# A change to a kernel

A Trainium2 kernel in raw Bass for eight cores. Each change is traced through the code before it is run; then its result is given, and at the end why.

## The inputs

From the reference program:

~~~python
kernel_name = 'mk_prb_d2_jaxref_r8_879a21'
~~~

The reference program's inputs, by name, type and shape, before any split over the cores:

~~~text
L0_attn_inputs: float32 [4, 512, 512]
L0_attn_conv_w: float32 [3, 512, 384]
L0_attn_conv_b: float32 [384]
L0_attn_wq: float32 [128, 16, 64]
L0_attn_bq: float32 [16, 64]
L0_attn_wk: float32 [128, 16, 64]
L0_attn_bk: float32 [16, 64]
L0_attn_wv: float32 [128, 16, 64]
L0_attn_bv: float32 [16, 64]
L0_attn_wo: float32 [16, 64, 128]
L0_attn_bo: float32 [128]
L0_attn_proj_w: float32 [128, 512]
L0_attn_proj_b: float32 [512]
L0_ffn_W_base: float32 [512, 512]
L0_ffn_b_base: float32 [512]
L0_ffn_W_router: float32 [8, 512]
L0_ffn_A_stack: float32 [8, 16, 512]
L0_ffn_B_stack: float32 [8, 512, 16]
L1_attn_wq: float32 [512, 512]
L1_attn_bq: float32 [512]
L1_attn_wk: float32 [512, 512]
L1_attn_bk: float32 [512]
L1_attn_wv: float32 [512, 512]
L1_attn_bv: float32 [512]
L1_attn_wl: float32 [512, 512]
L1_attn_bl: float32 [512]
L1_ffn_qweight_gu: uint32 [64, 2752]
L1_ffn_qzeros_gu: uint32 [4, 344]
L1_ffn_scales_gu: float32 [4, 2752]
L1_ffn_g_idx_gu: int32 [512]
L1_ffn_qweight_down: uint32 [172, 512]
L1_ffn_qzeros_down: uint32 [10, 64]
L1_ffn_scales_down: float32 [10, 512]
L1_ffn_g_idx_down: int32 [1376]
~~~

## The kernel

This version passes the check below. Parts that the changes do not touch are left out, as marked.

~~~python
import math
from contextlib import ExitStack
import concourse.bass as bass
from concourse import mybir
F32 = mybir.dt.float32
BF16 = mybir.dt.bfloat16
U32 = mybir.dt.uint32
U16 = mybir.dt.uint16
U8 = mybir.dt.uint8
I32 = mybir.dt.int32
ALU = mybir.AluOpType
ACT = mybir.ActivationFunctionType
AX_X = mybir.AxisListType.X
P = 128
CORES = 8
BATCH, SEQ, D = 4, 512, 512
L = BATCH * SEQ // CORES
HALVES = SEQ // L
NT = L // P
KD = D // P
EPS = 1e-5
TAPS = 3
# ... lines 23 to 26 left out
HG = 4
# ... lines 28 to 30 left out
ORDER = tuple((hg, b) for first in range(0, NHG - 2) for hg, b in ((first, 0), (first, 1))) + tuple((hg, b) for b in range(NBLK) for hg in range(NHG - 2, NHG))
# ... lines 32 to 50 left out
H1, DH1 = 32, 16
N_W1 = 3 * KD * D
STAGE = 92 * 1024
KEYS_AT = 32768 + 4096 + 4096 + 16384
QPARTS = (0, 0, 0, 1, 1, 2)
KPARTS = (0, 1, 2, 0, 1, 0)
KS = len(QPARTS) * DH1
HPT = P // DH1
NQ = D // P
NQK = 2 * NQ
TPG = 4
NG = P // TPG
NCH = NT
HB = NG // 2
OB = 4
OA = NG // OB
INTER = 1376
FT = -(-INTER // P)
NPACK = 8
G_GU, G_D = D // P, INTER // P
GU_COLS = 2 * FT * P
GU_ROW = GU_COLS + GU_COLS // NPACK
D_ROW = D + D // NPACK
N_INDEX = KD + FT
C_SHIFT, C_LOW, C_ONES, C_GROUP, C_WRAPPED, N_CONTROL = N_INDEX, N_INDEX + 1, N_INDEX + 2, N_INDEX + 3, N_INDEX + 4, N_INDEX + 5
B_CONV, B_Q, B_K, B_V, B_O, B_Q1, B_K1 = 0, 3, 11, 19, 27, 28, 32
# ... lines 77 to 86 stand in the diff
SIZE = {F32: 4, BF16: 2, U32: 4, I32: 4}
SBUF_FIRST = 16512
class Sbuf:
    def __init__(self, nc):
        self.nc, self.next = nc, SBUF_FIRST
    def __call__(self, name, shape, dt, offset):
        return self.nc.alloc_sbuf_tensor_at(name, shape, dt, offset=offset)
    def bytes_of(self, shape, dt):
        return -(-math.prod(shape[1:]) * SIZE[dt] // 32) * 32
    def small(self, name, shape, dt=F32):
        t = self(name, shape, dt, self.next)
        self.next += self.bytes_of(shape, dt)
        return t
    def room(self, size):
        first = self.next
        self.next += size
        return first
    def row(self, offset, shapes):
        made = []
        for name, shape, dt in shapes:
            made.append(self(name, shape, dt, offset))
            offset += self.bytes_of(shape, dt)
        return made
def layer0(nc, ctx, at, ps, x, w_conv_in, w_rest_in, bias_f, proj_b, base_b, ident, ident_bf, causal, iota8,
           w1_in, gu_packed_in, gu_table, gu_zeros, index_rows, d_packed_in, d_table, index_in, keep):
    x1, idf, w_conv, xin, w1, gu, idx, w1_loaded, w, dpk, sh, bf = (keep[n] for n in "x1 idf w_conv xin w1 gu idx w1_loaded w_rest dpk sh bf".split())
    def sem(name):
        return ctx.enter_context(nc.semaphore(name))
    sb = at.small
    pk, zt = at.row(at.stage + KEYS_AT, (("pk", [P, KD, GU_COLS // 4], U32), ("zt", [P, 2, GU_COLS // 4], U32)))
    xT, conv, kh, prob, probT, qh, vh, a, har, hT, brow = at.row(at.stage, (
        ("xT", [P, KD, LC], F32), ("conv", [P, 3, L], F32), ("kh", [P, NPAIR, 2, L], F32), ("prob", [P, 3, HG * P], F32),
        ("probT", [P, 2, HG * P], F32), ("qh", [P, NPAIR, L], F32), ("vh", [P, NBLK, H0 * DH0], F32), ("a", [P, L], F32),
        ("har", [P, NT, AR], F32), ("hT", [P, L], F32), ("brow", [P, D], F32)))
    o, brow2, neg = at.row(at.stage + KEYS_AT + 6 * GU_COLS, (("o", [P, NPAIR, L], F32), ("brow2", [P, D], F32), ("neg", [P, HG * P], BF16)))
    tab, = at.row(at.stage + 4 * (KD * LC + 3 * L + 2 * NPAIR * L), (("tab", [P, GU_COLS // 2], F32),))
    ir, near, same, chosen = at.row(at.stage + 4 * (KD * LC + 3 * L + 2 * NPAIR * L + 3 * HG * P + 2 * HG * P + NPAIR * L), (
        ("ir", [P, P], I32), ("near", [P, P], F32), ("same", [P, P], F32), ("chosen", [P, P], F32)))
    idb = sb("idb", [P, P], BF16)
    io8 = sb("io8", [P, NT * NE])
# ... lines 127 to 130 left out
    sums = sb("sums", [P, 3, HG])
# ... lines 132 to 137 left out
    rmx = sb("rmx", [P, NT])
    rp = sb("rp", [P, NT, NE])
    rs = sb("rs", [P, NT])
    top = sb("top", [P, NT, 8])
    topi = sb("topi", [P, NT, 8], U32)
    topf = sb("topf", [P, NT, 8])
    wsel = sb("wsel", [P, NT, 2])
    eq = sb("eq", [P, 2, NT, NE])
    comb = sb("comb", [P, NT, NE])
    MM, SC, PT, AV, BASE = 0, 2, 4, 5, 6
    CONV = (MM, MM + 1, BASE)
    XT = SC
# ... lines 150 to 158 left out
    index_chain, index_ready, gu_nib, gu_z_turned, gu_z_split, gu_sum = (
        sem(n) for n in "index_chain index_ready gu_nib gu_z_turned gu_z_split gu_sum".split())
# ... lines 161 to 177 left out
    SELECTED = 2
    GROUPS = ((0, 512), (512, 1024), (1024, GU_COLS // 2))
    CHOICE = ((XT, XT + 1, XT + 2, XT + 3), (MM, MM + 1, BASE, BASE + 1), (XT, XT + 1, XT + 2, XT + 3))
# ... lines 181 to 188 left out
    gi, shift_gu, low, ones = sh[:, 0:N_INDEX], *(sh[:, n:n + 1].bitcast(U32) for n in (C_SHIFT, C_LOW, C_ONES))
# ... lines 190 to 192 left out
    def gu_turned(dve, k):
        z = gu[:, k, GU_COLS:GU_ROW].bitcast(U32)
        dve.wait_ge(gu_in[k], 16)
        dve.tensor_scalar(z, z, ones, None, ALU.bitwise_xor).then_inc(gu_z_turned, 1)
    def gu_split(dve, k):
        zv = gu[:, k, GU_COLS:GU_ROW].bitcast(U32).rearrange("p (b n) -> p b n", b=2 * FT)
# ... lines 199 to 204 left out
    def gu_summed(dve, k):
# ... lines 206 to 208 left out
        dve.tensor_tensor(v, v, zt[:, k % 2, :].bitcast(U16), ALU.add).then_inc(gu_sum, 1)
    def gu_scaled(dve, k, half):
        c = slice(half * GU_COLS // 2, (half + 1) * GU_COLS // 2)
# ... lines 212 to 215 left out
        dve.scalar_tensor_tensor(v, pk[:, k, :].bitcast(U8)[:, c], 16.0, v, ALU.subtract, ALU.mult).then_inc(gu_made, 1)
    keep["gu_steps"] = (gu_nibbles, gu_turned, gu_split, gu_summed, gu_scaled)
    def mm_bank(use, hg=0):
        n = {"q": 3 * hg + (hg > 0), "k": 3 * hg + 1 + (hg > 0), "v": 3 * hg + 2 + (hg > 0), "ar": 3, "hT": 3 * NHG + 1, "wo": 3 * NHG + 2}[use]
        return MM + n % 2
    def tile_rows(t):
        return min(P, LC - t * P)
    def on_sync(sp):
# ... lines 224 to 229 left out
        sp.dma_start(idf[:], ident).then_inc(ident_in, 16)
        sp.dma_start(w_conv[:, 0:CONV_LOAD], w_conv_in[:, 0:CONV_LOAD]).then_inc(conv_in[0], 16)
        for n in range(1, N_CONV_LOADS):
            c = slice(n * CONV_LOAD, (n + 1) * CONV_LOAD)
            sp.dma_start(w_conv[:, c], w_conv_in[:, c]).then_inc(conv_in[n], 16)
            packed(n - 1)
        sp.dma_start(bf[:], bias_f).then_inc(const_in, 16)
# ... lines 237 to 239 left out
        def rest(n):
            c = slice(*REST_LOADS[n])
# ... lines 242 to 250 left out
        for n in range(3):
            c = slice(n * KD * D, (n + 1) * KD * D)
            sp.dma_start(w1[:, c], w1_in[:, c]).then_inc(w1_loaded[n], 16)
# ... lines 254 to 257 left out
    def on_pool(pool):
# ... lines 259 to 263 left out
        def gather(k):
            first, table = (GU_COLS, gu_zeros) if k < SELECTED else (0, gu_table)
            pool.indirect_dma_start(gu[:, k, first:GU_ROW], None, table, bass.IndirectOffsetOnAxis(idx[:, k:k + 1], 0)).then_inc(gu_in[k], 16)
# ... lines 267 to 272 left out
        for n, c in enumerate((slice(0, 1), slice(1, NTC))):
# ... lines 274 to 281 left out
        for s in range(STEPS):
            pool.wait_ge(rsum_ready, s + 1)
            pv = prob[:, s % 3, :].rearrange("p (h k) -> p h k", h=HG)
            pool.tensor_tensor(pv, pv, spread(rsum[:, s % 3, :], P), ALU.mult).then_inc(prob_ready, 1)
            if s == S_RESIDUAL:
                pool.wait_ge(brow_in, 32)
                pool.tensor_tensor(brow[:], brow[:], brow2[:], ALU.add).then_inc(brow_ready, 1)
                pool.wait_ge(brow_ready, 1)
                pool.wait_ge(res_in, 16)
            if S_RESIDUAL <= s < S_RESIDUAL + NT:
                t = s - S_RESIDUAL
                pool.tensor_tensor(x1[:, t, :], x1[:, t, :], brow[:], ALU.add).then_inc(res_ready, 1)
# ... lines 294 to 307 left out
    def on_act(act):
        def spread_out(n):
            first, end = GROUPS[n]
            for r in range(KD):
                c = r % 2 * GU_COLS // 2
                act.wait_ge(group_full, KD * n + r + 1)
                act.activation(gu[:, r // 2, c + first:c + end], ps[:, CHOICE[n][r], 0:end - first], ACT.Copy).then_inc(group_out, 1)
        def bias(col, r=slice(0, P)):
            return bf[r, col:col + 1]
        def queries(hg):
            act.wait_ge(q_full, hg + 1)
            for hp in range(2):
                act.activation(qh[:, 2 * hg + hp, :], ps[:, mm_bank("q", hg), hp * L:(hp + 1) * L], ACT.Identity,
                               bias=bias(B_Q + 2 * hg + hp)).then_inc(q_ready, 1)
        def even_keys(hg):
            act.wait_ge(k_full, hg + 1)
            r = slice(0, DH0)
            for hp in range(2):
                act.activation(kh[r, 2 * hg + hp, 0, :], ps[r, mm_bank("k", hg), hp * L:(hp + 1) * L], ACT.Identity,
                               bias=bias(B_K + 2 * hg + hp, r)).then_inc(k_even_ready, 1)
        def exps(s):
# ... lines 329 to 331 left out
            for h in range(HG):
                e = act.activation(prob[:, s % 3, h * P:(h + 1) * P], ps[:, SC + s % 2, h * P:(h + 1) * P], ACT.Exp,
                                   bias=nmx[:, s % 3, h:h + 1], scale=DH0 ** -0.5, accum_out=sums[:, s % 3, h:h + 1])
            e.then_inc(exp_done, 1)
        def outputs(s):
            hg, b = ORDER[s]
            act.wait_ge(av_done, s + 1)
            c = slice(0, L) if s < PAIRED else slice(b * P, (b + 1) * P)
            for hp in range(2):
                act.activation(o[:, 2 * hg + hp, c], ps[:, AV, hp * L + c.start:hp * L + c.stop], ACT.Identity,
                               bias=bias(B_V + 2 * hg + hp)).then_inc(o_ready, 1)
# ... lines 343 to 347 left out
        def projected(t):
            act.wait_ge(wo_done, t + 1)
            act.activation(a[:, t * P:(t + 1) * P], ps[:, mm_bank("wo"), t * P:(t + 1) * P], ACT.Identity, bias=bias(B_O)).then_inc(a_ready, 1)
        for k in range(0, KD, 2):
            act.wait_ge(xt_done, k + 1)
            act.activation(xT[:, k, :], ps[:, XT + k, 0:LC], ACT.Copy).then_inc(xT_act, 1)
        spread_out(2)
        act.wait_ge(const_in, 16 * N_CONST)
        for m in range(3):
            act.wait_ge(conv_full, m + 1)
            act.activation(conv[:, m, :], ps[:, CONV[m], 0:L], ACT.Identity, bias=bias(B_CONV + m)).then_inc(conv_ready, 1)
# ... lines 359 to 362 left out
        act.activation(har[:], ps[:, mm_bank("ar"), 0:NT * AR].rearrange("p (t n) -> p t n", t=NT), ACT.Copy).then_inc(har_ready, 1)
        queries(1)
        even_keys(1)
        for s in range(STEPS + 3):
# ... lines 367 to 374 left out
            if s == S_ADAPTERS:
                act.wait_ge(hT_full, 1)
                act.activation(hT[:], ps[:, mm_bank("hT"), 0:L], ACT.Copy).then_inc(hT_ready, 1)
# ... lines 378 to 384 left out
    def on_dve(dve):
        def norm():
# ... lines 387 to 393 left out
            def guarded(first, end, n):
                dve.wait_ge(mv_done, end)
                dve.tensor_scalar(veps[:, first:end], mv[:, first:end, 1], EPS, None, ALU.add).then_inc(ve_ready, 1)
# ... lines 397 to 405 left out
            for t in range(NTC):
                v = xin[0:tile_rows(t), t, :]
                dve.wait_ge(rstd_ready, min(t, 1) + 1)
                dve.tensor_scalar(v, v, mv[0:tile_rows(t), t, 0:1], rstd[0:tile_rows(t), t:t + 1], ALU.subtract, ALU.mult).then_inc(xn_ready, 1)
        def choose():
# ... lines 411 to 419 left out
            dve.scalar_tensor_tensor(chosen[:], near[:], wrapped, same[:], ALU.is_equal, ALU.add).then_inc(choice_chain, 1)
# ... lines 421 to 435 left out
        def odd_keys(hg):
            dve.wait_ge(k_full, hg + 1)
            r = slice(DH0, P)
            for hp in range(2):
                dve.tensor_scalar(kh[r, 2 * hg + hp, 1, :], ps[r, mm_bank("k", hg), hp * L:(hp + 1) * L],
                                  bf[r, B_K + 2 * hg + hp:B_K + 2 * hg + hp + 1], None, ALU.add).then_inc(k_odd_ready, 1)
# ... lines 442 to 471 left out
        def router_combine():
# ... lines 473 to 476 left out
            for j in range(2):
                e = dve.tensor_tensor(eq[:, j, :, :], eq[:, j, :, :], spread(wsel[:, :, j], NE), ALU.mult)
            chain(12, e)
            chain(R_STEPS, dve.tensor_tensor(comb[:], eq[:, 0, :, :], eq[:, 1, :, :], ALU.add))
        def router_weigh():
            for t in range(NT):
                hv = har[:, t, 0:ER].rearrange("p (e r) -> p e r", e=NE)
                dve.scalar_tensor_tensor(hv, hv, LORA_SCALE, spread(comb[:, t, :], RANK), ALU.mult, ALU.mult).then_inc(comb_ready, 1)
        ROUTER = (router_shift, router_probs, router_top, router_share, router_combine, router_weigh)
        def maxes(s):
            dve.wait_ge(sc_full, s + 1)
            dve.tensor_reduce(mx[:, s % 3, :], ps[:, SC + s % 2, :].rearrange("p (h k) -> p h k", h=HG), AX_X, ALU.max).then_inc(mx_ready, 1)
# ... lines 489 to 491 left out
            dve.tensor_scalar(nmx[:, s % 3, :], mx[:, s % 3, :], -DH0 ** -0.5, None, ALU.mult).then_inc(nmx_ready, 1)
        def recips(s):
# ... lines 494 to 496 left out
            dve.reciprocal(rsum[:, s % 3, :], sums[:, s % 3, :]).then_inc(rsum_ready, 1)
# ... lines 498 to 502 left out
        def tile_sum(t):
            dve.wait_ge(base_full, t + 1)
            dve.wait_ge(res_ready, NT)
            dve.tensor_tensor(x1[:, t, :], ps[:, BASE + t, :], x1[:, t, :], ALU.add).then_inc(x1_ready, 1)
            dve.wait_ge(x1_ready, t + 1)
            dve.bn_stats(keep["stats1"][:, t, :], x1[:, t, :]).then_inc(st1_done, 1)
        def tile_moments(t):
# ... lines 510 to 513 left out
            dve.tensor_scalar(keep["veps1"][:, t:t + 1], keep["mv1"][:, t, 1:2], EPS, None, ALU.add).then_inc(keep["ve1_ready"], 1)
# ... lines 515 to 518 left out
        for k in range(1, KD, 2):
            dve.wait_ge(xt_done, k + 1)
            dve.tensor_copy(xT[:, k, :], ps[:, XT + k, 0:LC]).then_inc(xT_dve, 1)
# ... lines 522 to 538 left out
        for s in range(STEPS + 3):
# ... lines 540 to 553 left out
            if s in S_ROUTER:
                ROUTER[S_ROUTER.index(s)]()
    def on_pe(pe):
        def transposes_in():
            for t in range(NTC):
                pe.wait_ge(xn_ready, t + 1)
                for k in range(KD):
                    r = tile_rows(t)
                    last = pe.transpose(ps[:, XT + k, t * P:t * P + r], xin[0:r, t, k * P:(k + 1) * P], idf[0:r, 0:r])
                    if t == NTC - 1:
                        last.then_inc(xt_done, 1)
        def scales_chosen(n):
            first, end = GROUPS[n]
            for r in range(KD):
                own = slice(P // KD * r, P // KD * r + G_GU)
                pe.matmul(ps[:, CHOICE[n][r], 0:end - first], chosen[own, :], tab[own, first:end], start=True, stop=True).then_inc(group_full, 1)
        def convolution():
            for j in range(TAPS):
                for k in range(KD):
# ... lines 573 to 580 left out
                    first, end = j + k == 0, j == TAPS - 1 and k == KD - 1
                    for m in range(3):
                        last = pe.matmul(ps[:, CONV[m], 0:L], w_conv[:, c + m * W:c + (m + 1) * W], xT[:, k, j:j + L], start=first, stop=end)
# ... lines 584 to 624 left out
        def tokens(t):
            return slice(1 + t * P, 1 + (t + 1) * P)
        def project_ar():
# ... lines 628 to 630 left out
            for t in range(NT):
                for k in range(KD):
                    last = pe.matmul(ps[:, mm_bank("ar"), t * AR:(t + 1) * AR], xT[:, k, tokens(t)], w[:, R_AR + k * AR:R_AR + (k + 1) * AR],
                                     start=(k == 0), stop=(k == KD - 1))
            last.then_inc(ar_full, 1)
        def base(t):
            pe.wait_ge(rest_in[4], 16)
            for k in range(KD):
                last = pe.matmul(ps[:, BASE + t, :], xT[:, k, tokens(t)], w[:, R_BASE + k * D:R_BASE + (k + 1) * D], start=(k == 0), stop=False, skip_group_check=True)
            if t == NT - 1:
                last.then_inc(base_read, 1)
        def scores(s):
# ... lines 643 to 649 left out
            bank = ps[:, SC + s % 2, :]
            pe.matmul(bank, idb[:], neg[:], start=True, stop=False, skip_group_check=True)
            for hp in range(2):
                last = pe.matmul(bank[:, hp * 2 * P:(hp + 1) * 2 * P], qh[:, 2 * hg + hp, b * P:(b + 1) * P],
                                 kh[:, 2 * hg + hp, :, b * P:(b + 1) * P], start=False, stop=(hp == 1), skip_group_check=True)
            last.then_inc(sc_full, 1)
        def transposes(s):
# ... lines 657 to 659 left out
            for h in range(HG):
                last = pe.transpose(ps[:, PT, h * P:(h + 1) * P], prob[:, s % 3, h * P:(h + 1) * P], idf[:])
            last.then_inc(tr_full, 1)
        def weighted(s):
# ... lines 664 to 671 left out
            for h in range(HG):
                r, c = DH0 * (h % 2), h // 2 * L + b * P
                last = pe.matmul(ps[r:r + DH0, AV, c:c + P], vh[:, b, (hg * HG + h) * DH0:(hg * HG + h + 1) * DH0],
                                 probT[:, s % 2, h * P:(h + 1) * P], start=True, stop=True, skip_group_check=True)
            last.then_inc(av_done, 1)
        def out_proj(hg, c, evacuated):
# ... lines 678 to 681 left out
            for hp in range(2):
                n = 2 * hg + hp
                last = pe.matmul(ps[:, mm_bank("wo"), c], w[:, R_WO + n * W:R_WO + (n + 1) * W], o[:, n, c], start=(n == 0), stop=(n == NPAIR - 1), skip_group_check=True)
            if hg == NHG - 1:
                last.then_inc(wo_done, 1)
        def added(t):
            pe.wait_ge(a_ready, t + 1)
            pe.matmul(ps[:, BASE + t, :], a[:, t * P:(t + 1) * P], w[:, R_PROJ:R_PROJ + D], start=False, stop=True, skip_group_check=True).then_inc(base_full, 1)
        def adapters(t):
            pe.wait_ge(hT_ready, 1)
            pe.wait_ge(rest_in[6], 16)
            pe.matmul(ps[:, BASE + t, :], hT[:, t * P:(t + 1) * P], w[:, R_B:R_B + D], start=False, stop=False, skip_group_check=True)
        def adapters_turned():
            pe.wait_ge(comb_ready, NT)
            pe.wait_ge(k_even_ready, 2 * NHG)
            pe.wait_ge(k_odd_ready, 2 * NHG)
            for t in range(NT):
                last = pe.transpose(ps[:, mm_bank("hT"), t * P:(t + 1) * P], har[:, t, 0:ER], idf[:])
# ... lines 700 to 716 left out
        for s in range(STEPS + 3):
# ... lines 718 to 724 left out
            if s in S_BASE:
                base(S_BASE.index(s))
            if s == S_ADAPTERS:
                adapters_turned()
                out_proj(0, slice(0, L), NBLK)
            if s == STEPS:
                out_proj(1, slice(0, L), PAIRED)
            if s == STEPS + 1:
                for t in range(NT):
                    adapters(t)
                out_proj(NHG - 2, slice(0, P), PAIRED + 2)
                out_proj(NHG - 1, slice(0, P), PAIRED + 4)
# ... lines 737 to 739 left out
            if s == STEPS + 2:
                out_proj(NHG - 2, slice(P, L), PAIRED + 6)
            if 3 <= s:
                weighted(s - 3)
        out_proj(NHG - 1, slice(P, L), PAIRED + 8)
        added(1)
    return on_sync, on_pool, on_act, on_dve, on_pe
def layer1(nc, ctx, at, ps, bias_f, bv1, d_table, qk_dram, out, keep):
    x1, idf, w1, gu, d, idx, mv, w1_loaded, dpk, sh, bf = (keep[n] for n in "x1 idf w1 gu d idx mv1 w1_loaded dpk sh bf".split())
    def sem(name):
        return ctx.enter_context(nc.semaphore(name))
    sb = at.small
    NH = 4
    third = 4 * KD * D
# ... lines 754 to 765 stand in the diff
    mx, sm, rs = at.row(at.stage + 32768 + 4096, (("mx1", [P, NCH, NG], F32), ("sm1", [P, NCH, NG], F32), ("rs1", [P, NCH, NG], F32)))
# ... lines 767 to 798 stand in the diff
            sp.wait_ge(s_["lo_ready"], u + 1)
            sp.dma_start(qk_dram[u // NQ, u % NQ].rearrange("w p t -> p w t"), qk3[:, u, :, :]).then_inc(qk_out[u // NQ], 16)
            if u % NQ == NQ - 1:
                n, dst, parts = ((0, qb, QPARTS), (1, kb, KPARTS))[u // NQ]
                sp.wait_ge(qk_out[n], 16 * NQ)
                for place, part in enumerate(parts):
                    src = bass.AP(qk_dram.tensor, (n * NQ * 3 + part) * P * L, [[HPT * L, DH1], [3 * P * L, NQ], [1, HPT * L]])
                    own = dst[place:KS:len(parts), :, :].rearrange("p (u h) t -> p u (h t)", h=HPT)
                    sp.dma_start(own, src).then_inc(qk_in, 16)
        for t in range(NT):
            sp.wait_ge(s_["y_done"], t + 1)
            sp.dma_start(out[t * P:(t + 1) * P, :], x1[:, t, :]).then_inc(out_out, 16)
        sp.wait_ge(out_out, 16 * NT)
    def on_pool(pool):
        def gather(n):
            pool.indirect_dma_start(d[:, n, :], None, d_table, bass.IndirectOffsetOnAxis(idx[:, KD + n:KD + n + 1], 0)).then_inc(d_in, 16)
# ... lines 815 to 908 stand in the diff
            dve.wait_ge(keep["rstd_ready1"], t + 1)
            dve.tensor_scalar(xn[:, t, :].rearrange("p (b r) -> p b r", b=NPACK), x1[:, t, :].rearrange("p (r b) -> p b r", b=NPACK),
                              mv[:, t, 0:1], rstd[:, t:t + 1], ALU.subtract, ALU.mult).then_inc(s_["xn_ready1"], 1)
        def rest(u):
# ... lines 913 to 933 stand in the diff
                g = slice(hf * HB, (hf + 1) * HB)
                v = ps[:, SC + hf, :].rearrange("p (g t) -> p g t", t=H1)
                dve.tensor_reduce(mx[:, c, g], v, AX_X, ALU.max).then_inc(s_["mx_ready1"], 1)
            for hf in range(2):
                g = slice(hf * HB, (hf + 1) * HB)
                v = ps[:, SC + hf, :].rearrange("p (g t) -> p g t", t=H1)
                dve.wait_ge(s_["mx_ready1"], 2 * c + 2)
                dve.tensor_tensor(S[:, c, g, :], v, spread(mx[:, c, g], H1), ALU.subtract).then_inc(s_["sub_ready"], 1)
        def sums(c):
            dve.wait_ge(s_["exp_ready"], c + 1)
            dve.tensor_reduce(sm[:, c, :], S[:, c, :, :], AX_X, ALU.add).then_inc(s_["sum_ready"], 1)
            dve.wait_ge(s_["sum_ready"], c + 1)
            dve.reciprocal(rs[:, c, :], sm[:, c, :]).then_inc(s_["rs_ready"], 1)
# ... lines 947 to 966 stand in the diff
            dve.tensor_scalar(v, v, shift, low, ALU.logical_shift_right, ALU.bitwise_and).then_inc(s_["d_nib"], 1)
        def d_prepared():
            dve.wait_ge(d_in, 16 * FT)
            z, half = d[:, :, D:D_ROW].bitcast(U32), D // NPACK
            dve.tensor_scalar(z, z, ones, None, ALU.bitwise_xor).then_inc(s_["d_z_turned"], 1)
            dve.wait_ge(s_["d_z_turned"], 1)
            dve.wait_ge(s_["lo_ready"], NQK)
            dve.tensor_scalar(dzt[:, :, 0:half], z, low, None, ALU.bitwise_and).then_inc(s_["d_z_split"], 1)
        def d_summed():
            z, half = d[:, :, D:D_ROW].bitcast(U32), D // NPACK
# ... lines 977 to 979 left out
            v = dpk[:].rearrange("p n c -> p (n c)").bitcast(U16)
            dve.tensor_tensor(v, v, dzt[:].rearrange("p n c -> p (n c)").bitcast(U16), ALU.add).then_inc(s_["d_sum"], 1)
        def d_scaled(n):
            dve.wait_ge(s_["d_sum"], 1)
            v = d[:, n, 0:D]
            dve.scalar_tensor_tensor(v, dpk[:, n, :].bitcast(U8), 16.0, v, ALU.subtract, ALU.mult).then_inc(s_["d_made"], 1)
        def gated(m):
            b = m % 2
            dve.wait_ge(s_["th_done"], m + 1)
            dve.scalar_tensor_tensor(gs[:, b, :], th[:, b, :], 1.0, ps[:, MM + b, 0:L], ALU.add, ALU.mult).then_inc(s_["gs_done"], 1)
# ... lines 990 to 996 stand in the diff
        tile_moments(1)
        norm(1)
        nibbles, turned, split, summed, scaled = keep["gu_steps"]
        for k in LATE:
            nibbles(dve, k)
            turned(dve, k)
            split(dve, k)
            summed(dve, k)
# ... lines 1005 to 1012 stand in the diff
                value_rows(0)
        value_rows(1)
        gated(0)
# ... lines 1016 to 1023 stand in the diff
                gated(m)
            for f, c in before.get(m, ()):
                f(c)
            if 2 < m + 1 < FT:
                d_scaled(m + 1)
            for f, c in after.get(m, ()):
                f(c)
        for t in range(NT):
            dve.wait_ge(s_["down_done"], FT + t)
            dve.wait_ge(s_["x1c_ready"], NCH)
            v = x1[:, t, :].rearrange("p (i b) -> p b i", b=2)
            dve.scalar_tensor_tensor(v, ps[:, ACC + t, :].rearrange("p (b i) -> p b i", b=2), 0.5, v, ALU.mult, ALU.add).then_inc(s_["y_done"], 1)
    def on_pe(pe):
        def transposes_in(c):
            pe.wait_ge(s_["xn_ready1"], c + 1)
            for k in range(KD):
                last = pe.transpose(ps[:, XT[c][k // 2], k % 2 * P:(k % 2 + 1) * P], xn[:, c, k * P:(k + 1) * P], idf[:])
# ... lines 1041 to 1059 stand in the diff
            for k in range(KD):
                n = (2 * KD + k) * D
                last = pe.matmul(ps[:, V[c], :], xT[:, k, c * P:(c + 1) * P], w1[:, n:n + D], start=(k == 0), stop=(k == KD - 1))
            last.then_inc(s_["v_full1"], 1)
        def scores(c):
            pe.wait_ge(qk_in, 16 * (len(QPARTS) + len(KPARTS)))
            if c > 0:
                pe.wait_ge(s_["sub_ready"], 2 * c)
            for g in range(NG):
                for q in range(TPG):
                    t = c * P + NG * q + g
                    col = (g % HB) * H1
                    last = pe.matmul(ps[32 * q:32 * q + 32, SC + g // HB, col:col + H1], qb[:, :, t], kb[:, :, t],
# ... lines 1073 to 1109 stand in the diff
                for k in range(KD):
                    last = pe.matmul(ps[:, MM + m % 2, up * L:(up + 1) * L], gu_tile(m, k, up), xT[:, k, :], start=(k == 0), stop=(k == KD - 1))
            last.then_inc(s_["gu_full"], 1)
        def down(n):
            if n == 0:
                pe.wait_ge(s_["r_ready"], NQK)
            pe.wait_ge(s_["h_ready"], n + 1)
            pe.wait_ge(s_["d_made"], n + 1)
            for t in range(NT):
                last = pe.matmul(ps[:, ACC + t, :], h[:, n % NH, t * P:(t + 1) * P], d[:, n, 0:D], start=(n == 0), stop=(n == FT - 1), skip_group_check=True)
                if t == NT - 1 or n == FT - 1:
                    last.then_inc(s_["down_done"], 1)
        for c in range(NCH):
            transposes_in(c)
            for u in range(NQK):
                project_qk(u, c)
# ... lines 1126 to 1133 stand in the diff
                weighted(M_WEIGHTED.index(m))
            if m >= LAG:
                down(m - LAG)
        for n in range(FT - LAG, FT):
            down(n)
    return on_sync, on_pool, on_act, on_dve, on_pe
def block_kernel(nc, x, w_conv_in, w_rest_in, bias_f, proj_b, base_b, w1_in, bv1, gu_packed_in, gu_table, gu_zeros, index_rows, d_packed_in, d_table, index_in,
                 ident, ident_bf, causal, iota8, out):
    qk_dram = nc.dram_tensor("qk_dram", [2, NQ, 3, P, L], BF16, kind="Internal").ap()
    with ExitStack() as ctx:
        at = Sbuf(nc)
        keep = {"x1": at.small("x1", [P, NT, D]), "idf": at.small("idf", [P, P]), "gu": at.small("gu", [P, KD, GU_ROW]),
                "idx": at.small("idx", [P, N_INDEX], U32), "sh": at.small("sh", [P, N_CONTROL], I32),
                "stats1": at.small("stats1", [P, NT, 6]), "mv1": at.small("mv1", [P, NT, 2]), "veps1": at.small("veps1", [P, NT]), "rstd1": at.small("rstd1", [P, NT]), "dpk": at.small("dpk", [P, FT, D // 4], U32), "bf": at.small("bf", [P, N_BF])}
        at.w1 = at.room(4 * N_W1)
        keep["w_conv"], keep["xin"] = at.row(at.w1, (("w_conv", [P, N_CONV], F32), ("xin", [P, NTC, D], F32)))
        keep["w1"] = at("w1", [P, N_W1], F32, at.w1)
        at.rest = at.room(max(4 * N_REST, 4 * FT * (D_ROW + D // 4)))
        keep["w_rest"], keep["d"] = at("w_rest", [P, N_REST], F32, at.rest), at("d", [P, FT, D_ROW], F32, at.rest)
        at.stage = at.room(STAGE)
        keep["d_in"] = ctx.enter_context(nc.semaphore("d_in"))
        keep["w1_loaded"] = [ctx.enter_context(nc.semaphore(f"w1_loaded{n}")) for n in range(3)]
        for n in ("gu_made", "dpk_in", "base_full", "st1_done", "ve1_ready", "rstd_ready1"):
            keep[n] = ctx.enter_context(nc.semaphore(n))
        ps = ctx.enter_context(nc.psum_tensor("ps", [P, 8, 512], F32))
        first_layer = layer0(nc, ctx, at, ps, x, w_conv_in, w_rest_in, bias_f, proj_b, base_b, ident, ident_bf, causal, iota8,
                             w1_in, gu_packed_in, gu_table, gu_zeros, index_rows, d_packed_in, d_table, index_in, keep)
        second_layer = layer1(nc, ctx, at, ps, bias_f, bv1, d_table, qk_dram, out, keep)
# ... lines 1162 to 1198 left out
def kernel(**inputs):
# ... lines 1200 to 1204 left out
    w_rest = np.concatenate([
        a["L0_attn_wq"].reshape(W, H0 * DH0), a["L0_attn_wk"].reshape(W, H0 * DH0), a["L0_attn_wv"].reshape(W, H0 * DH0),
        tiles(np.concatenate([a["L0_ffn_A_stack"].reshape(ER, D).T, a["L0_ffn_W_router"].T], 1)), tiles(a["L0_ffn_W_base"].T),
        tiles(a["L0_attn_wo"].reshape(H0 * DH0, W)), a["L0_attn_proj_w"],
        a["L0_ffn_B_stack"].transpose(0, 2, 1).reshape(ER, D)], 1)
    by_d = lambda w: np.ascontiguousarray(w.reshape(-1, HPT, DH1, *w.shape[1:]).swapaxes(1, 2)).reshape(w.shape)
    bias_f = np.concatenate([a[n].reshape(-1, P).T for n in (
        "L0_attn_conv_b", "L0_attn_bq", "L0_attn_bk", "L0_attn_bv", "L0_attn_bo")]
        + [by_d(a[n]).reshape(-1, P).T for n in ("L1_attn_bq", "L1_attn_bk")], 1)
    by_nibble = np.arange(D).reshape(D // NPACK, NPACK).T.reshape(-1)
    wv1 = a["L1_attn_wv"].reshape(H1, DH1, D).transpose(1, 0, 2).reshape(D, D)
    bv1 = a["L1_attn_bv"].reshape(H1, DH1).T.reshape(D)
    w1 = np.concatenate([tiles(w.T[by_nibble]) for w in (by_d(a["L1_attn_wq"]), by_d(a["L1_attn_wk"]), wv1)], 1)
# ... lines 1218 to 1221 left out
    index = np.concatenate([a["L1_ffn_g_idx_gu"][by_nibble], padded(a["L1_ffn_g_idx_down"], 0)[rows]]).reshape(-1, P).T
    index = np.concatenate([index, control], 1).astype(np.int32)
# ... lines 1224 to 1233 left out
    shared = {
        "w_conv_in": tiles(a["L0_attn_conv_w"].reshape(TAPS * D, 3 * W)), "w_rest_in": w_rest, "bias_f": bias_f,
        "proj_b": a["L0_attn_proj_b"], "base_b": a["L0_ffn_b_base"], "w1_in": w1, "bv1": bv1,
        "gu_packed_in": words(np.concatenate([gu_bytes, gu_bytes], 0).reshape(P, -1)), "gu_table": gu_table, "gu_zeros": gu_zeros, "index_rows": index_rows,
        "d_packed_in": words(d_bytes.reshape(P, -1)), "d_table": d_table, "index_in": index,
        "ident": np.eye(P, dtype=np.float32), "ident_bf": np.eye(P).astype(ml_dtypes.bfloat16),
        "causal": np.tile(above, (1, HG)), "iota8": np.tile(np.arange(NE, dtype=np.float32), (P, NT)),
# ... lines 1241 to 1250 left out
~~~

## The check

Each version is built for the chip and then run in the instruction-level simulator with its race detector on. The run must end, and the outputs must be finite and agree with the reference within bounds. A version can fail by a data race, a semaphore race, a deadlock, NaN or inf, wrong values, a read of memory that it has not written, or a refusal by the build. The simulator fills memory that was never written with NaN and refuses most reads of bytes that still belong to an earlier tile.

## Change 1, to the kernel above

~~~diff
--- before.py
+++ after.py
@@ -77,10 +77,6 @@
 N_BF = 36
 def spread(ap, n):
     return ap.unsqueeze(2).broadcast_to([ap.shape[0], ap.shape[1], n])
-def by_place(ap):
-    return ap.rearrange("p (c q g) -> p c q g", q=TPG, g=NG)
-def by_token(ap):
-    return ap.rearrange("p (c g q) -> p c q g", q=TPG, g=NG)
 def carrier_of(nc, ctx, name):
     s = ctx.enter_context(nc.semaphore(name))
     return lambda eng: eng.sem_inc(s, 1)
@@ -754,12 +750,8 @@
     yf, vT = at.row(at.w1, (("yf", [P, NCH, D], F32), ("vT", [P, NCH, D], F32)))
     S, = at.row(at.w1 + third, (("S", [P, NCH, NG, H1], F32),))
     th, gs, h = at.row(at.w1 + 2 * third, (("th", [P, 2, L], F32), ("gs", [P, 2, L], F32), ("h", [P, NH, L], F32)))
-    vb, xT, xn, qb, kb, vp3, qk3 = at.row(at.stage, (
-        ("vb", [P, NCH, NG, 2, TPG, 2, DH1], BF16), ("xT1", [P, KD, L], F32), ("xn1", [P, NT, D], F32),
-        ("qb", [KS, H1, L], BF16), ("kb", [KS, H1, L], BF16), ("vp3", [P, NCH, NG, 3, DH1], BF16), ("qk3", [P, NQK, 3, L], BF16)))
-    pp, osb = at.row(at.stage + KEYS_AT - 16384, (("pp", [P, NCH, 3, NG * H1], BF16), ("osb", [P, OA, OB, H1], F32)))
-    T, cx, ct = at.row(at.stage + KEYS_AT + 16384 + 6144, (
-        ("T", [P, NCH, NG * H1], F32), ("cx", [P, OA * TPG, DH1], F32), ("ct", [P, NCH // 2, DH1, H1], F32)))
+    T, ct, qk3 = at.row(at.stage, (("T", [P, NCH, NG * H1], F32), ("ct", [P, NCH, DH1, H1], F32), ("qk3", [P, NQK, 3, L], BF16)))
+    xT, xn, qb, kb = at.row(at.stage + 32768, (("xT1", [P, KD, L], F32), ("xn1", [P, NT, D], F32), ("qb", [KS, H1, L], BF16), ("kb", [KS, H1, L], BF16)))
     dzt = at("dzt", [P, FT, D // 4], U32, at.rest + 4 * FT * D_ROW)
     rf = at("rf", [P, 2, L], F32, at.rest + 4 * FT * D_ROW)
     bvb = at("bvb", [P, D], F32, at.stage + STAGE - 4 * D)
@@ -767,32 +759,29 @@
     veps = keep["veps1"]
     rstd = keep["rstd1"]
     MM, ACC, SC, OUT = 0, 2, 4, 6
-    TR = SC
     XT, QK, V = ((OUT, SC), (SC + 1, OUT)), (MM + 1, ACC, ACC + 1, SC), (MM, OUT + 1)
     carry = carrier_of(nc, ctx, "carrier1")
     const_in, qk_in, out_out = sem("const1_in"), sem("qk_in"), sem("out_out")
     qk_out = [sem("q_out"), sem("k_out")]
     d_in = keep["d_in"]
-    names = ("zeroed1 xn_ready1 xt_done1 xT_act1 xT_dve1 "
+    names = ("xn_ready1 xt_done1 xT_act1 "
              "qk_full v_full1 hi_ready r_ready mid_ready lo_ready y_ready sc_full1 mx_ready1 sub_ready exp_ready "
-             "vT_ready vh_ready vr_ready vm_ready vl_ready v_hm_placed v_l_placed sum_ready rs_ready p_ready T_ready ph_ready T_rest pm_ready pl_ready "
-             "av_done1 o_ready1 otr_full cx_ready ct_ready x1c_ready gu_full th_done gs_done h_ready down_done y_done "
+             "vT_ready sum_ready rs_ready p_ready T_ready "
+             "av_done1 ct_ready x1c_ready gu_full th_done gs_done h_ready down_done y_done "
              "d_nib d_z_turned d_z_split d_sum d_made")
     s_ = {n: sem(n) for n in names.split()}
-    def v_view(c):
-        return vT[:, c, :].rearrange("p (d g) -> p g d", g=NG)
     def gu_tile(m, k, up):
         c = (2 * m + up) * P
         return gu[:, k, c:c + P]
     shift, low, ones = (sh[:, n:n + 1].bitcast(U32) for n in (C_SHIFT, C_LOW, C_ONES))
-    M_SCORES, M_WEIGHTED, M_TURNED = (3, 4), (7, 8), (8, 9)
+    M_SCORES, M_WEIGHTED = (4, 5), (7, 8)
     LATE = (KD - 1,)
     LAG = 3
     D_SECOND = 4 * R_WO // (4 * D_ROW)
-    def placed(c, k):
-        return xT[:, k:k + 2, c * P:(c + 1) * P].rearrange("p k (q g) -> p k q g", q=TPG)
+    def projected_in(c, k):
+        return xT[:, k:k + 2, c * P:(c + 1) * P]
     def turned_in(c, k):
-        return ps[:, XT[c][k // 2], 0:2 * P].rearrange("p (k g q) -> p k q g", k=2, g=NG)
+        return ps[:, XT[c][k // 2], 0:2 * P].rearrange("p (k t) -> p k t", k=2)
     def on_sync(sp):
         sp.dma_start(bvb[:], bass.AP(bv1.tensor, 0, [[0, P], [1, D]])).then_inc(const_in, 16)
         for u in range(NQK):
@@ -815,94 +804,49 @@
         def last_qk(u):
             pool.wait_ge(s_["mid_ready"], u + 1)
             pool.tensor_tensor(qk3[:, u, 2, :], rf[:, u % 2, :], qk3[:, u, 1, :], ALU.subtract).then_inc(s_["lo_ready"], 1)
-        def v_rest(c):
-            pool.wait_ge(s_["vh_ready"], c + 1)
-            pool.tensor_tensor(v_view(c), v_view(c), vp3[:, c, :, 0, :], ALU.subtract).then_inc(s_["vr_ready"], 1)
-        def v_last(c):
-            pool.wait_ge(s_["vm_ready"], c + 1)
-            pool.tensor_tensor(vp3[:, c, :, 2, :], v_view(c), vp3[:, c, :, 1, :], ALU.subtract).then_inc(s_["vl_ready"], 1)
         def normalise(c):
             pool.wait_ge(s_["rs_ready"], c + 1)
             pool.tensor_tensor(S[:, c, :, :], S[:, c, :, :], spread(rs[:, c, :], H1), ALU.mult).then_inc(s_["p_ready"], 1)
-        def last_part(c):
-            pool.wait_ge(s_["pm_ready"], c + 1)
-            pool.tensor_tensor(pp[:, c, 2, :], T[:, c, :], pp[:, c, 1, :], ALU.subtract).then_inc(s_["pl_ready"], 1)
         def context(c):
             pool.wait_ge(s_["ct_ready"], c + 1)
             v = x1[:, c, :].rearrange("p (h d) -> p h d", d=DH1)
-            pool.tensor_tensor(v, v, ct[:, 0, :, :].rearrange("p d h -> p h d"), ALU.add).then_inc(s_["x1c_ready"], 1)
+            pool.tensor_tensor(v, v, ct[:, c, :, :].rearrange("p d h -> p h d"), ALU.add).then_inc(s_["x1c_ready"], 1)
         pool.wait_ge(keep["base_full"], NT)
         for n in range(D_SECOND, FT):
             gather(n)
         for u in range(NQK):
-            g = slice(u % NQ * (NG // NQ), (u % NQ + 1) * (NG // NQ))
-            pool.memset(vb[:, u // NQ, g].rearrange("p g n q w d -> p (g n q w d)").bitcast(U32), 0).then_inc(s_["zeroed1"], 1)
-        for u in range(NQK):
             last_qk(u)
-        for c in range(NCH):
-            v_rest(c)
-        for c in range(NCH):
-            v_last(c)
-        for f, c in ((normalise, 0), (normalise, 1), (last_part, 0), (last_part, 1), (context, 0), (context, 1)):
+        for f, c in ((normalise, 0), (normalise, 1), (context, 0), (context, 1)):
             f(c)
     def on_act(act):
-        def qk_parts(u):
-            act.wait_ge(s_["qk_full"], u // 2 + 1)
-            act.activation(qk3[:, u, 0, :], ps[:, QK[u // 2], u % 2 * L:(u % 2 + 1) * L], ACT.Identity, bias=bf[:, B_Q1 + u:B_Q1 + u + 1]).then_inc(s_["hi_ready"], 1)
+        def qk_high(u):
+            act.wait_ge(s_["qk_full"], u + 1)
+            act.activation(qk3[:, u, 0, :], ps[:, QK[u % NQ], u // NQ * L:(u // NQ + 1) * L], ACT.Identity, bias=bf[:, B_Q1 + u:B_Q1 + u + 1]).then_inc(s_["hi_ready"], 1)
+        def qk_mid(u):
             act.wait_ge(s_["r_ready"], u + 1)
             act.activation(qk3[:, u, 1, :], rf[:, u % 2, :], ACT.Copy).then_inc(s_["mid_ready"], 1)
-        def v_first(c):
-            act.wait_ge(s_["vT_ready"], c + 1)
-            act.activation(vp3[:, c, :, 0, :], v_view(c), ACT.Copy).then_inc(s_["vh_ready"], 1)
-        def v_mid(c):
-            act.wait_ge(s_["vr_ready"], c + 1)
-            act.activation(vp3[:, c, :, 1, :], v_view(c), ACT.Copy).then_inc(s_["vm_ready"], 1)
-        def place_l(c):
-            act.wait_ge(s_["vl_ready"], c + 1)
-            act.wait_ge(s_["zeroed1"], NQK)
-            for q in range(TPG):
-                r = slice(32 * q, 32 * q + 32)
-                last = act.activation(vb[r, c, :, 1, q, 0, :], vp3[r, c, :, 2, :], ACT.Copy)
-            last.then_inc(s_["v_l_placed"], 1)
         def exps(c):
             act.wait_ge(s_["sub_ready"], 2 * c + 2)
             v = S[:, c, :, :].rearrange("p g t -> p (g t)")
             act.activation(v, v, ACT.Exp, scale=DH1 ** -0.5).then_inc(s_["exp_ready"], 1)
-        def prob_hi(c):
-            act.wait_ge(s_["T_ready"], c + 1)
-            act.wait_ge(s_["sc_full1"], NCH)
-            act.activation(pp[:, c, 0, :], T[:, c, :], ACT.Copy).then_inc(s_["ph_ready"], 1)
-        def prob_mid(c):
-            act.wait_ge(s_["T_rest"], c + 1)
-            act.activation(pp[:, c, 1, :], T[:, c, :], ACT.Copy).then_inc(s_["pm_ready"], 1)
-        def o_copy(c):
-            act.wait_ge(s_["av_done1"], c + 1)
-            if c > 0:
-                act.wait_ge(s_["otr_full"], c)
-            for hf in range(2):
-                act.activation(osb[:, :, 2 * hf:2 * hf + 2, :].rearrange("p a b h -> p b a h"),
-                               ps[:, OUT + hf, :].rearrange("p (b a h) -> p b a h", b=2, h=H1), ACT.Copy).then_inc(s_["o_ready1"], 1)
         def gate_tanh(m):
             act.wait_ge(s_["gu_full"], m + 1)
             if m >= 2:
                 act.wait_ge(s_["gs_done"], m - 1)
             act.activation(th[:, m % 2, :], ps[:, MM + m % 2, 0:L], ACT.Tanh, scale=0.5).then_inc(s_["th_done"], 1)
-        for c, k in ((0, 0), (0, 2), (1, 0)):
+        for c, k in ((0, 0), (0, 2), (1, 0), (1, 2)):
             act.wait_ge(s_["xt_done1"], 2 * c + k // 2 + 1)
-            act.activation(placed(c, k), turned_in(c, k), ACT.Copy).then_inc(s_["xT_act1"], 1)
+            act.activation(projected_in(c, k), turned_in(c, k), ACT.Copy).then_inc(s_["xT_act1"], 1)
+        qk_high(0)
         for u in range(NQK):
-            qk_parts(u)
-        v_first(0)
-        gate_tanh(0)
-        v_first(1)
-        v_mid(0)
-        gate_tanh(1)
-        v_mid(1)
-        at = {2: ((place_l, 0),), 3: ((place_l, 1), (exps, 0)), 4: ((exps, 1),), 5: ((prob_hi, 0), (prob_mid, 0)), 6: ((prob_hi, 1), (prob_mid, 1)), 7: ((o_copy, 0),), 8: ((o_copy, 1),)}
+            if u + 1 < NQK:
+                qk_high(u + 1)
+            qk_mid(u)
+        at = {M_SCORES[0]: (exps, 0), M_SCORES[1]: (exps, 1)}
         for m in range(FT):
-            if m > 1:
-                gate_tanh(m)
-            for f, c in at.get(m, ()):
+            gate_tanh(m)
+            if m in at:
+                f, c = at[m]
                 f(c)
     def on_dve(dve):
         def norm(t):
@@ -913,21 +857,14 @@
             dve.wait_ge(s_["hi_ready"], u + 1)
             if u >= 2:
                 dve.wait_ge(s_["lo_ready"], u - 1)
-            dve.scalar_tensor_tensor(rf[:, u % 2, :], ps[:, QK[u // 2], u % 2 * L:(u % 2 + 1) * L], bf[:, B_Q1 + u:B_Q1 + u + 1], qk3[:, u, 0, :], ALU.add, ALU.subtract).then_inc(s_["r_ready"], 1)
+            dve.scalar_tensor_tensor(rf[:, u % 2, :], ps[:, QK[u % NQ], u // NQ * L:(u // NQ + 1) * L], bf[:, B_Q1 + u:B_Q1 + u + 1], qk3[:, u, 0, :], ALU.add, ALU.subtract).then_inc(s_["r_ready"], 1)
         def value_rows(c):
             dve.wait_ge(const_in, 16)
             dve.wait_ge(s_["v_full1"], c + 1)
-            dve.wait_ge(s_["qk_full"], NQ // 2)
+            dve.wait_ge(s_["qk_full"], NQ)
             dve.tensor_tensor(yf[:, c, :], ps[:, V[c], :], bvb[:], ALU.add).then_inc(s_["y_ready"], 1)
             dve.wait_ge(s_["y_ready"], c + 1)
             dve.transpose(vT[:, c, :], yf[:, c, :]).then_inc(s_["vT_ready"], 1)
-        def place_hm(c):
-            dve.wait_ge(s_["vm_ready"], c + 1)
-            dve.wait_ge(s_["zeroed1"], NQK)
-            for q in range(TPG):
-                r = slice(32 * q, 32 * q + 32)
-                last = dve.tensor_copy(vb[r, c, :, 0, q, :, :], vp3[r, c, :, 0:2, :])
-            last.then_inc(s_["v_hm_placed"], 1)
         def max_sub(c):
             dve.wait_ge(s_["sc_full1"], c + 1)
             for hf in range(2):
@@ -947,20 +884,9 @@
         def turn(c):
             dve.wait_ge(s_["p_ready"], c + 1)
             dve.transpose(T[:, c, :], S[:, c, :, :].rearrange("p g t -> p (g t)")).then_inc(s_["T_ready"], 1)
-        def prob_rest(c):
-            dve.wait_ge(s_["ph_ready"], c + 1)
-            dve.tensor_tensor(T[:, c, :], T[:, c, :], pp[:, c, 0, :], ALU.subtract).then_inc(s_["T_rest"], 1)
         def fold(c):
-            dve.wait_ge(s_["otr_full"], c + 1)
-            if c > 0:
-                dve.wait_ge(s_["ct_ready"], c)
-            for hf in range(2):
-                v = ps[:, TR + hf, :].rearrange("p (n w d) -> p n d w", w=2, d=DH1)
-                dve.tensor_reduce(cx[:, hf * HB:(hf + 1) * HB, :], v, AX_X, ALU.add).then_inc(s_["cx_ready"], 1)
-            dve.wait_ge(s_["cx_ready"], 2 * c + 2)
-            if c > 0:
-                dve.wait_ge(s_["x1c_ready"], c)
-            dve.transpose(ct[:, 0, :, :].rearrange("p d h -> p (d h)"), cx[:].rearrange("p n d -> p d n")).then_inc(s_["ct_ready"], 1)
+            dve.wait_ge(s_["av_done1"], c + 1)
+            dve.transpose(ct[:, c, :, :].rearrange("p d h -> p (d h)"), ps[:, OUT + c, :]).then_inc(s_["ct_ready"], 1)
         def d_nibbles():
             dve.wait_ge(keep["dpk_in"], 16)
             v = dpk[:].rearrange("p n c -> p (n c)")
@@ -990,7 +916,7 @@
             dve.wait_ge(s_["gs_done"], m + 1)
             if m >= NH:
                 dve.wait_ge(s_["down_done"], m - NH + 1)
-            dve.tensor_tensor(by_token(h[:, m % NH, :]), by_place(gs[:, b, :]), by_place(ps[:, MM + b, L:2 * L]), ALU.mult).then_inc(s_["h_ready"], 1)
+            dve.tensor_tensor(h[:, m % NH, :], gs[:, b, :], ps[:, MM + b, L:2 * L], ALU.mult).then_inc(s_["h_ready"], 1)
         tile_sum, tile_moments = keep["tile_steps"]
         norm(0)
         tile_sum(1)
@@ -1005,8 +931,6 @@
             for half in range(2):
                 scaled(dve, k, half)
         d_nibbles()
-        dve.wait_ge(s_["xt_done1"], 2 * NCH)
-        dve.tensor_copy(placed(1, 2), turned_in(1, 2)).then_inc(s_["xT_dve1"], 1)
         for u in range(NQK):
             rest(u)
             if u == 1:
@@ -1016,8 +940,9 @@
         d_prepared()
         gated(1)
         d_summed()
-        d_scaled(0)
-        before = {2: ((place_hm, 0), (d_scaled, 1), (d_scaled, 2)), 3: ((max_sub, 0),), 4: ((sums, 0), (max_sub, 1), (place_hm, 1)), 5: ((turn, 0), (sums, 1), (prob_rest, 0)), 6: ((turn, 1), (prob_rest, 1))}
+        for n in range(3):
+            d_scaled(n)
+        before = {4: ((max_sub, 0),), 5: ((sums, 0), (max_sub, 1)), 6: ((turn, 0), (sums, 1)), 7: ((turn, 1),)}
         after = {8: ((fold, 0),), 9: ((fold, 1),)}
         for m in range(FT):
             if m > 1:
@@ -1041,19 +966,19 @@
                 if k % 2:
                     last.then_inc(s_["xt_done1"], 1)
         def input_ready(c, k):
-            pe.wait_ge(s_["xT_act1"], (k // 2 + 1, KD // 2 + 1)[c])
-            if c == 1 and k >= 2:
-                pe.wait_ge(s_["xT_dve1"], 1)
+            pe.wait_ge(s_["xT_act1"], c * (KD // 2) + k // 2 + 1)
         def project_qk(u, t):
             if t == 0 and u % NQ == 0:
                 pe.wait_ge(w1_loaded[u // NQ], 16)
+            if t == NCH - 1 and u >= NQ:
+                pe.wait_ge(s_["r_ready"], u - NQ + 1)
             for k in range(KD):
                 if u == 0:
                     input_ready(t, k)
                 c = (u // NQ * KD + k) * D + u % NQ * P
-                first = u % 2 * L + t * P
-                last = pe.matmul(ps[:, QK[u // 2], first:first + P], w1[:, c:c + P], xT[:, k, t * P:(t + 1) * P], start=(k == 0), stop=(k == KD - 1), skip_group_check=True)
-            if t == NCH - 1 and u % 2:
+                first = u // NQ * L + t * P
+                last = pe.matmul(ps[:, QK[u % NQ], first:first + P], w1[:, c:c + P], xT[:, k, t * P:(t + 1) * P], start=(k == 0), stop=(k == KD - 1), skip_group_check=True)
+            if t == NCH - 1:
                 last.then_inc(s_["qk_full"], 1)
         def project_v(c):
             pe.wait_ge(w1_loaded[2], 16)
@@ -1073,37 +998,21 @@
                                      start=True, stop=True, skip_group_check=True)
             last.then_inc(s_["sc_full1"], 1)
         def weighted(c):
-            pe.wait_ge(s_["pl_ready"], c + 1)
-            pe.wait_ge(s_["v_hm_placed"], c + 1)
-            pe.wait_ge(s_["v_l_placed"], c + 1)
-            if c > 0:
-                pe.wait_ge(s_["o_ready1"], 2 * c)
-            if c == 0:
-                pe.wait_ge(s_["y_ready"], NCH)
+            pe.wait_ge(s_["T_ready"], c + 1)
+            pe.wait_ge(s_["vT_ready"], NCH)
             for g in range(NG):
-                out_g = ps[:, OUT + g // HB, (g % HB) * H1:(g % HB + 1) * H1]
-                p3 = [pp[:, c, n, g * H1:(g + 1) * H1] for n in range(3)]
-                v_hm, v_l0 = (vb[:, c, g, n, :, :, :].rearrange("p q w d -> p (q w d)") for n in range(2))
-                for n in range(3):
-                    pe.matmul(out_g, v_hm, p3[n], start=(n == 0), stop=False, skip_group_check=True)
-                last = pe.matmul(out_g, v_l0, p3[0], start=False, stop=True, skip_group_check=True)
+                for q in range(TPG):
+                    own = slice(32 * q, 32 * q + 32)
+                    last = pe.matmul(ps[own, OUT + c, :].rearrange("p (d g) -> p g d", g=NG)[:, g, :], T[own, c, g * H1:(g + 1) * H1],
+                                     vT[own, c, :].rearrange("p (d g) -> p g d", g=NG)[:, g, :], start=True, stop=True, skip_group_check=True)
             last.then_inc(s_["av_done1"], 1)
-        def transposes_out(c):
-            pe.wait_ge(s_["o_ready1"], 2 * c + 2)
-            if c == 0:
-                pe.wait_ge(s_["sub_ready"], 2 * NCH)
-            else:
-                pe.wait_ge(s_["cx_ready"], 2 * c)
-            for n in range(OA):
-                last = pe.transpose(ps[:, TR + n // 4, (n % 4) * P:(n % 4 + 1) * P], osb[:, n, :, :].rearrange("p b h -> p (b h)"), idf[:])
-            last.then_inc(s_["otr_full"], 1)
         def gate_up(m):
             if m == 0:
                 pe.wait_ge(keep["gu_made"], 2 * KD)
             if m < 2:
                 pe.wait_ge(s_["y_ready"], 1)
                 if m == 1:
-                    pe.wait_ge(s_["r_ready"], 2)
+                    pe.wait_ge(s_["r_ready"], NQ + 1)
             else:
                 pe.wait_ge(s_["h_ready"], m - 1)
             for up in range(2):
@@ -1126,8 +1035,6 @@
             project_v(c)
         for m in range(FT):
             gate_up(m)
-            if m in M_TURNED:
-                transposes_out(M_TURNED.index(m))
             if m in M_SCORES:
                 scores(M_SCORES.index(m))
             if m in M_WEIGHTED:
~~~

### Trace

1. Hunks in order.
   - `by_place` and `by_token` are deleted.
   - Layout: `vb`, `vp3`, `pp`, `osb` and `cx` go. `T`, `ct` and `qk3` sit at `at.stage`; `xT`, `xn`, `qb`, `kb` at `at.stage + 32768`. `ct` gets one slot per chunk.
   - Names: several semaphores go; `placed` becomes `projected_in`; `turned_in` keeps token order; `M_SCORES` becomes (4, 5).
   - Pool: memsets, v parts and `last_part` go; `context` reads `ct[:, c]`.
   - ACT: `qk_parts` splits into `qk_high`/`qk_mid`, one ahead; all four turned copies are here.
   - DVE: `rest` uses bank `QK[u % NQ]`; `value_rows` waits `qk_full` 4; `fold` transposes from PSUM; `gated` writes unpermuted; schedules move.
   - PE: `project_qk` has a new bank map and an `r_ready` wait; `weighted` is 256 fp32 matmuls; `transposes_out` goes; `gate_up(1)` waits `r_ready` 5.

2. Layout sums. `T` is 2·1024·4 = 8192 bytes, `ct` 2·512·4 = 4096, `qk3` 8·3·256·2 = 12288, ending at 24576, below 32768. From 32768: `xT` 4096, `xn` 4096, `qb` 16384, `kb` 16384, ending at 73728. The old `vb` was 32768 bytes, so these four keep their addresses; `mx` at 36864 still lies on `xn`, and `bvb` at 92160 is clear. Nothing grows.

3. Does the moved `qk3`, at 12288 to 24576, overwrite live first-layer data? The implied head sizes put `kh` and the start of `prob` there. The first write is `qk_high(0)` after `act.wait_ge(s_["qk_full"], u + 1)`. That increment follows all first-layer matmuls on PE, and the Trainium skill's TensorE page states that matmuls finish in program order. Pool's `prob` writes feed PE transposes through `prob_ready`. `T` and `ct` are written much later. Nothing live remains there.

4. Does `T` need the removed `sc_full1` wait? That wait protected `pp`, which lay at 57344 − 16384 = 40960, on `qb`. `T` at 0 to 8192 overlaps neither `qb` nor `kb`. The Pool memset waits belonged to `vb`, which no remaining printed line reads.

5. Turned copies. `xt_done1` counts 1, 2 for chunk 0 and 3, 4 for chunk 1. ACT waits 1, 2, 3, 4, and `input_ready` waits `xT_act1` at 1, 2, then 3, 4. Bank 4 is both `XT[0][1]` and `QK[3]`; `project_qk(3, 0)` follows the u=0 wait for 2, so ACT's read is over. Bank 6 is reused by chunk 1 after the same wait. Closed.

6. `project_qk` banks are 1, 2, 3, 4 for u=0..3 at columns 0..255, and the same banks at 256..511 for u=4..7. Each chunk's group runs all four k before another starts, so `start` clearing the bank's bits hurts no open sum.
   Can PE write bank 1 for u=4, t=1 while ACT or DVE reads u=0? `pe.wait_ge(s_["r_ready"], u - NQ + 1)` asks 1, which follows `rest(0)`, itself after `hi_ready` 1. For u=7 it asks 4, that is `rest(3)`. At t=0 no reader has started.
   ACT against DVE: `qk_high(u+1)` may overlap `rest(u)`, but the banks are u+1 and u modulo 4. `qk_high(u+2)` is behind `qk_mid(u)`, which waits `r_ready` u+1. No collision.

7. Does this new cycle of waits hang? PE emits `qk_full` 1 to 4 freely. ACT runs high 0, high 1, mid 0, high 2, mid 1, high 3, mid 2, high 4. DVE runs `rest(0)`, `rest(1)`, then `value_rows(0)` needing `v_full1` 1 and `qk_full` 4, both free. `rest(2)` needs `hi_ready` 3 and `lo_ready` 1, which comes from mid 0 through Pool. PE u=4 needs `r_ready` 1, so `qk_full` 5 arrives for `qk_high(4)`; u=7 needs `rest(3)`, which asks `lo_ready` 2 from mid 1. `rest(7)` asks `lo_ready` 6. All advance. `rf` slot u%2 is reused only after `lo_ready` u−1, covering both its readers.

8. `value_rows` writes `yf` and `vT` over the first third of `w1` (4096 + 4096 of 8192 bytes), the q weights. `qk_full` 4 means u=3, t=1 is done, the same event as the former count 2 at two u's each. The k and v thirds are overwritten only after scores and `gu_full`.

9. Bank reuse after projection. `gate_up(0)` takes bank 0 after `y_ready` 1. `gate_up(1)` takes bank 1 after `r_ready` 5, the read of u=4, its last tenant. `down(0)` takes 2 and 3 after `r_ready` 8. Scores take 4 and 5 after `qk_in`, which follows all `lo_ready`. `weighted` takes 6 and 7 after `vT_ready` 2, which follows the read of `V[1]` = bank 7.

10. Schedule by hand. PE at m=4 runs `gate_up(4)`, `scores(0)`, `down(1)`; DVE at 4 runs `gated(4)` with `down_done` 1 from m=3, then `max_sub(0)`. PE at 5 needs `h_ready` 4 and `sub_ready` 2: both come. DVE at 5 does `gated(5)` (`down_done` 2), `sums(0)` after ACT's `exps(0)`, and `max_sub(1)`; ACT's `exps(1)` follows. DVE at 6 turns chunk 0 and at 7 turns chunk 1. PE at 7 waits `T_ready` 1, at 8 `T_ready` 2; `gated(7)` needs `down(3)`, issued at m=6. `fold(0)` comes after `gated(8)`, which needs `down(4)`, issued at m=7 behind `weighted(0)`. `fold(1)` at 9 needs `av_done1` 2 from m=8. FT is 11, so every step occurs. No cycle. `d_scaled(0..2)` follow `d_summed`, then m=2 scales 3.

11. Index algebra with plain token order. Place 32q+g is token 32q+g. `wv1` rows are d·32+h, so `vT[32q+h, d·32+g]` holds token 32q+g, head h. Scores give `S[32q+h, g, t]`; the block transpose gives `T[32q+t, g·32+h]`. The matmul contracts t and writes `[32q+h, d·32+g]`. `fold` transposes each 32×32 block d into `ct[32q+g, d·32+h]`, matching `"p d h -> p h d"` against x1's `(h d)`. `xT` is now natural, so `h` needs no reorder before `down`. Values are consistent, and `weighted` stays fp32 throughout.

12. Are the new operands legal? `T[own]`, `vT[own]` and the output all start at 32q, K=32, M=32, N=16; row start 96 already occurs in `scales_chosen`, output start 96 in `scores`. `fold` reads fp32 PSUM on DVE and writes SBUF, with one PSUM input.
    Do four row tiles writing one bank collide? The skill's PSUM page measures the error for different row tiles in one bank and quadrant. Here quadrant q is written only by row tile q. The same page also quotes a vendor rule against different row tiles in one bank at the same time, without the quadrant limit, so a residual doubt stays. Within a quadrant, each `start=True` matmul is complete in itself and writes disjoint columns.

13. `fold(0)` reads bank 6 after `av_done1` 1, while `weighted(1)` writes bank 7. Pool's `context(c)` waits `ct_ready`, and separate `ct` slots remove the reuse hazard. The final add waits `x1c_ready` 2.

14. No certain fault was found. The riskiest access is `weighted`'s four row tiles in one bank, kept apart by `ps[own, OUT + c, :]` giving each its own quadrant. Next is bank reuse by the k projections, closed by the `r_ready` wait. The forecast is a pass.

Verdict before the run: it passes the check (chance of passing: 84 in 100).

### Result

The version passed the check. It also gave the right result on a Trainium2 chip.

## Why change 1 passed

A near version failed with a data race:

~~~text
RaceCondition: Single-core race (core 0)
WRITE(qk3_120) without proper synchronization with prior op READ(zt_66) which is DVE instruction #124, but this WRITE is only synchronized with DVE instructions through #119.
Prior Instruction I-800 : DVE TensorTensor wait:S[gu_z_split]>=8 out=[dt.uint16@pk_65_set+4224:[[5632, 128], [1, 1408]]] in=[dt.uint16@pk_65_set+4224:[[5632, 128], [1, 1408]], dt.uint16@zt_66_set+1408:[[2816, 128], [1, 1408]]] op=AluOpType.add  update:S[gu_sum]++1
[cut]
~~~

From that version to this one (the hunks that bear on the fault; 8 others are left out):

~~~diff
--- before.py
+++ after.py
@@ -755,8 +751,6 @@
     S, = at.row(at.w1 + third, (("S", [P, NCH, NG, H1], F32),))
     th, gs, h = at.row(at.w1 + 2 * third, (("th", [P, 2, L], F32), ("gs", [P, 2, L], F32), ("h", [P, NH, L], F32)))
-    T, ct = at.row(at.stage, (("T", [P, NCH, NG * H1], F32), ("ct", [P, NCH, DH1, H1], F32)))
-    xT, xn, qb, kb, qk3 = at.row(at.stage + 32768, (
-        ("xT1", [P, KD, L], F32), ("xn1", [P, NT, D], F32),
-        ("qb", [KS, H1, L], BF16), ("kb", [KS, H1, L], BF16), ("qk3", [P, NQK, 3, L], BF16)))
+    T, ct, qk3 = at.row(at.stage, (("T", [P, NCH, NG * H1], F32), ("ct", [P, NCH, DH1, H1], F32), ("qk3", [P, NQK, 3, L], BF16)))
+    xT, xn, qb, kb = at.row(at.stage + 32768, (("xT1", [P, KD, L], F32), ("xn1", [P, NT, D], F32), ("qb", [KS, H1, L], BF16), ("kb", [KS, H1, L], BF16)))
     dzt = at("dzt", [P, FT, D // 4], U32, at.rest + 4 * FT * D_ROW)
     rf = at("rf", [P, 2, L], F32, at.rest + 4 * FT * D_ROW)
~~~

The easiest place to break was the address of `qk3`. The first layer leaves `zt` in use late: DVE runs `summed(dve, k)` for `LATE` k=3 after `norm(1)`, and the first `qk3` write on ACT waits only on `qk_full`. From the printed sizes, `pk` spans 57344 to 68608 of the stage and `zt` 68608 to 74240.

In the near version `qk3` followed `kb` in the row and began at 73728, so its first 512 bytes lay on the end of `zt`. Those 512 bytes are exactly `qk3[:, 0, 0, :]`, so the unnamed writer is likely `qk_high(0)`. The message names the reader: I-800, DVE #124, `pk` offset 4224 = 3·1408 and `zt` offset 1408, that is k=3, slot 1. The write was ordered only through DVE #119.

The new line `T, ct, qk3 = at.row(at.stage, ...)` puts `qk3` at 12288 to 24576, clear of `zt`. The kernel before the change was safe because `vp3` (6144 bytes) stood between, putting `qk3` at 79872. `kb` still covers `pk` and most of `zt`, but its DMA waits `lo_ready`, which follows `rest(0)` behind `summed` and `scaled`, the last readers of `zt` and `pk`, on DVE. The rule comes from the message: an overlapping write must be ordered after the earlier read.

The trace in hindsight. The forecast was right. Steps 2 and 3 decided it by computing the new `qk3` range, 12288 to 24576, and asking what still lived there. No step that the verdict rests on proved false; only "Nothing grows" in step 2 is too wide, since `ct` doubles from 2048 to 4096 bytes, though the stage itself does not grow.

The gap is an omission: no step places `zt` or asks what the old end of the row shared with the late `summed`, so the hazard that the near run shows was avoided without being named, and `kb` over `pk` and `zt` went untested. Step 3 also rests on left-out lines: the widths behind `kh` and `prob`, and the waits of `transposes`.

The doubt in step 12 about four row tiles writing one bank is settled for this kernel: the chip gave the right result.

To carry over. When removing a buffer lets a later one in the same row slide or move, compute its new byte range against every buffer the previous layer still reads late, and find the wait that orders its first write after that read.
